# A change to a kernel

A Trainium2 kernel in raw Bass. Each change is traced through the code before it is run; then its result is given, and at the end why.

## The inputs

From the reference program:

~~~python
kernel_name = 'mk_vit_tower_cls_d2_tok_img1024_r4_af2195'
~~~

The reference program's inputs, by name, type and shape:

~~~text
x: float32 [32, 3, 96, 96]
cls_tok: float32 [1, 1, 256]
L0_tok_W: float32 [768, 256]
L0_tok_b: float32 [256]
L0_attn_Wq: float32 [256, 256]
L0_attn_bq: float32 [256]
L0_attn_Wk: float32 [256, 256]
L0_attn_bk: float32 [256]
L0_attn_Wv: float32 [256, 256]
L0_attn_bv: float32 [256]
L0_attn_dist_emb: float32 [511, 16]
L0_attn_Wo: float32 [256, 256]
L0_attn_bo: float32 [256]
L0_attn_ln_gamma: float32 [256]
L0_attn_ln_beta: float32 [256]
L0_ffn_ln1_g: float32 [256]
L0_ffn_ln1_b: float32 [256]
L0_ffn_ln2_g: float32 [256]
L0_ffn_ln2_b: float32 [256]
L0_ffn_Wq: float32 [256, 256]
L0_ffn_bq: float32 [256]
L0_ffn_Wk: float32 [256, 256]
L0_ffn_bk: float32 [256]
L0_ffn_Wv: float32 [256, 256]
L0_ffn_bv: float32 [256]
L0_ffn_Wo: float32 [256, 256]
L0_ffn_bo: float32 [256]
L0_ffn_Wr: float32 [256, 8]
L0_ffn_br: float32 [8]
L0_ffn_e_w1: float32 [8, 256, 1024]
L0_ffn_e_b1: float32 [8, 1024]
L0_ffn_e_w2: float32 [8, 1024, 256]
L0_ffn_e_b2: float32 [8, 256]
L1_attn_Wq: float32 [256, 256]
L1_attn_bq: float32 [256]
L1_attn_Wk: float32 [256, 256]
L1_attn_bk: float32 [256]
L1_attn_Wv: float32 [256, 256]
L1_attn_bv: float32 [256]
L1_attn_Wo: float32 [256, 256]
L1_attn_bo: float32 [256]
L1_attn_m: float32 [16]
L1_ffn_qw: float32 [256, 256]
L1_ffn_qb: float32 [256]
L1_ffn_kw: float32 [256, 64]
L1_ffn_kb: float32 [64]
L1_ffn_vw: float32 [256, 64]
L1_ffn_vb: float32 [64]
L1_ffn_ow: float32 [256, 256]
L1_ffn_ob: float32 [256]
L1_ffn_gate_w: float32 [256, 8]
L1_ffn_w1: float32 [8, 256, 512]
L1_ffn_w2: float32 [8, 512, 256]
L1_ffn_norm1_w: float32 [256]
L1_ffn_norm2_w: float32 [256]
~~~

## The kernel

This version passes the check below. Parts that the changes do not touch are left out, as marked.

~~~python
from contextlib import ExitStack
import numpy as np
import concourse.bass as bass
from concourse import mybir
F32 = mybir.dt.float32
I32, U32 = mybir.dt.int32, mybir.dt.uint32
ALU = mybir.AluOpType
ACT = mybir.ActivationFunctionType
AX = mybir.AxisListType
IMAGES, PER = 32, 3
GROUPS = -(-IMAGES // PER)
PATCH, SIDE = 16, 6
SEQ = SIDE * SIDE + 1
TOK = PER * SEQ
E, HEADS, HD = 256, 16, 16
CT = E // 128
HC = HEADS // CT
PK = 3 * PATCH * PATCH // 128
K0, K1 = (SEQ + 1) // 2, SEQ // 2
HS = SEQ * HEADS
# ... lines 21 to 24 left out
EXPERTS = 8
F0, F1 = 1024, 512
CAPACITY = int(1.25 * IMAGES * SEQ * 2 / EXPERTS)
LAST_REAL = (IMAGES - (GROUPS - 1) * PER) * SEQ
# ... lines 29 to 34 stand in the diff
MASKED = -1e30
ROWS = ["a_bo", "a_g", "a_b", "f_bo", "l_bq", "l_bk", "l_bv", "l_bo", "g_ob", "g_n1", "g_n2"]
COLS = ["a_bq", "a_bk", "a_bv", "f_g1", "f_b1", "f_g2", "f_b2", "f_bq", "f_bk", "f_bv",
# ... lines 38 to 40 left out
def build_tower(nc, A):
    ctx = ExitStack()
    with ctx:
        def sb(name, shape, dtype=F32):
            return ctx.enter_context(nc.sbuf_tensor("sb_" + name, shape, dtype))
        def sem(name):
            return ctx.enter_context(nc.semaphore(name))
        bank = [ctx.enter_context(nc.psum_tensor(f"bank{i}", [128, 512], F32)) for i in range(8)]
        ident = sb("ident", [128, 128])
        head_of_row = sb("head_of_row", [128, HC])
        third_of_head = sb("third_of_head", [TOK, HEADS])
        causal = sb("causal", [TOK, SEQ])
        of_image = sb("of_image", [TOK, PER])
        same_head = sb("same_head", [128, 128])
# ... lines 55 to 67 stand in the diff
        wtok = sb("wtok", [128, PK, E])
        base = sb("base", [TOK, E])
        relq = sb("relq", [128, REL, HC])
        relk = sb("relk", [128, REL, HC])
# ... lines 72 to 79 stand in the diff
        def col(name, c):
# ... lines 81 to 87 stand in the diff
        GATE = sb("GATE", [TOK, GROUPS, EXPERTS])
        slot = sb("slot", [TOK, EXPERTS, GROUPS], U32)
        entry = sb("entry", [TOK, EXPERTS, GROUPS, 2])
        plan_f = sb("plan_f", [1, 2, 3, EXPERTS + 1])
        plan = sb("plan", [1, 2, 3, EXPERTS + 1], I32)
# ... lines 93 to 106 stand in the diff
        SUM_dram = nc.dram_tensor("SUM_dram", [GROUPS * TOK + TILE, E], F32, kind="Internal").ap()
        LIST_dram = [nc.dram_tensor(f"LIST_dram{i}", [EXPERTS * SLOTS[i], 2], F32, kind="Internal").ap()
                     for i in range(2)]
        rel_scratch = {n: nc.dram_tensor("scratch_" + n, [2, TOK, REL * HEADS], F32, kind="Internal").ap()
                       for n in ("q", "k")}
        def of_group(t, g, width=E):
            return t[:, bass.ds(g * width, width)]
        DVE_LINKS = {"rel": 10, "causal": 7, "gqa": 8}
        POOL_LINKS = {"rel": 2, "causal": 2, "gqa": 2}
        def attention(tag, banks, same_buffers=None):
# ... lines 117 to 122 left out
            for n, shape in dict(
                    xin=[TOK, E], h0=[TOK, E], res=[TOK, E], hold=[TOK, E], work=[TOK, E], work2=[TOK, E],
                    xT=[128, CT, TOK], qT=[128, CT, TOK], kT=[128, CT, TOK], qM=[128, CT, PER, TOK],
                    kB=[128, CT, TOK, HC], vB=[TOK, PER, E], sc=[TOK, HS], pr=[TOK, HS],
# ... lines 127 to 131 left out
            for n in ("x3", "xin", "xT_psum", "xT", "qk_psum", "v_psum", "qT", "kT", "qM", "kB", "vB", "s_psum",
                      "shifted", "exped", "probs", "pT_psum", "pT", "c_psum", "cx", "cT_psum", "cT", "o_psum",
                      "stat", "rstd", "stat2", "rstd2", "in2", "bias_in", "done", "dve", "pool"):
                L["s_" + n] = sem(f"{tag}_{n}")
            return L
        a1 = attention("rel", bank[0:4])
# ... lines 138 to 143 stand in the diff
        nT = sb("nT", [128, CT, TOK])
        gT = sb("gT", [128, CT, TOK])
        ln = dict(b=bank[0:4])
        kb_flat = a1["kB"][:].rearrange("p c t h -> p (c t h)")
# ... lines 148 to 154 left out
        for n in ("stat", "rstd", "xin", "xT_psum", "xT", "qkv_psum", "qkv", "squares", "norm2", "norm", "qn",
                  "km", "qT_psum", "qT", "kv_psum", "kv", "cT_psum", "cT", "o_psum", "bias_in", "done", "dve",
                  "pool"):
            ln["s_" + n] = sem("cos_" + n)
        LN_LINKS = 2
        s_const = sem("s_const")
        s_patch = sem("s_patch")
        s_tok = sem("s_tok")
        s_qe_psum = sem("s_qe_psum")
        s_qe = sem("s_qe")
        s_qe_out = [sem(f"s_qe_out{i}") for i in range(2)]
        s_rel_in = sem("s_rel_in")
        s_relsum = sem("s_relsum")
        s_nT_psum = sem("s_nT_psum")
        s_nT = sem("s_nT")
        s_log = sem("s_log")
        s_lg = sem("s_lg")
        s_scale = sem("s_scale")
        s_scale2 = sem("s_scale2")
        s_gT_psum = sem("s_gT_psum")
        s_gT = sem("s_gT")
        s_glog = sem("s_glog")
        s_glg = sem("s_glg")
# ... lines 178 to 184 stand in the diff
        s_tie_listed = sem("s_tie_listed")
# ... lines 186 to 192 stand in the diff
        s_shifted0 = sem("s_shifted0")
        s_y_sum = sem("s_y_sum")
        s_links = sem("s_links")
        RING = 4
# ... lines 197 to 201 left out
        s_fin_stat = sem("s_fin_stat")
        s_fin_rstd = sem("s_fin_rstd")
        s_fin = sem("s_fin")
        s_out = sem("s_out")
        s_fin_pool = sem("s_fin_pool")
        fin = dict(st=sb("fin_st", [TOK, GROUPS, 6]), mv=sb("fin_mv", [TOK, GROUPS, 2]),
                              va=sb("fin_va", [TOK, GROUPS]), rs=sb("fin_rs", [TOK, GROUPS]))
        loads = [(ident, A["c_ident"]), (head_of_row, A["c_head_of_row"]), (third_of_head, A["c_third"]),
# ... lines 210 to 216 stand in the diff
        carriers = [0]
        def idle_element():
            carriers[0] += 1
            return idle[0:1, carriers[0] - 1:carriers[0]]
        def carry_dve():
            nc.vector.memset(idle_element(), 0.0)
        def carry_pool():
# ... lines 224 to 265 stand in the diff
                    .then_inc(s_weights[b], 16)
                eng.dma_start(b_dn[b][:], A["eb2"][bass.ds(e, 1)].rearrange("o n -> (o n)").partition_broadcast(TILE))\
                    .then_inc(s_weights[b], 16)
        @block.sync
        def _(sp):
            for dst, src in loads:
                sp.dma_start(dst[:], src[:]).then_inc(s_const, 16)
            sp.dma_start(rows[:].rearrange("p r e -> p (r e)"),
                         A["rows"].rearrange("r e -> (r e)").partition_broadcast(TOK)).then_inc(s_const, 16)
            sp.dma_start(br0[:], A["br0"].partition_broadcast(TOK)).then_inc(s_const, 16)
            def send_relative(n):
                for i, way in enumerate(("q", "k")):
                    sp.wait_ge(s_qe, 6 * n + 3 * i + 3)
                    dst = rel_scratch[way][0]
                    sp.dma_start(dst, qe[:, i, :]).then_inc(s_qe_out[i], 16)
                for i, way in enumerate(("q", "k")):
                    sp.wait_ge(s_qe_out[i], 16 * (n + 1))
                    src = rel_scratch[way]
                    wide = REL * HEADS
                    for j in range(PER):
# ... lines 286 to 290 left out
                        dst = relb[j * SEQ:(j + 1) * SEQ, i, :]
                        if way == "k":
                            dst = dst.rearrange("p (r h) -> p r h", h=HEADS)
                        sp.dma_start(dst, bass.AP(tensor=src.tensor, offset=at, ap=ap)).then_inc(s_rel_in, 16)
            def relative_block(n, last=False):
                if not last:
                    sp.wait_ge(s_tok, n + 1)
                    at = bass.ds(n + 1, 1)
                    sp.dma_start(patches, A["xT"][at].rearrange("o p k t -> p (o k) t")).then_inc(s_patch, 16)
# ... lines 300 to 305 stand in the diff
            relative_block(GROUPS - 1, last=True)
            def lists(M):
                i_ = M["i"]
                sp.wait_ge(M["s_plan"], 1)
                sp.wait_ge(M["s_listed"], 16 * 2 * GROUPS)
                if M is m0:
                    more = sp.value_load(ties[0:1, 0:1], min_val=0, max_val=EXPERTS * IMAGES * SEQ)
# ... lines 313 to 336 stand in the diff
            def groups_of(t, lo, hi):
                return t[:, lo * E:hi * E].rearrange("t (g e) -> t g e", e=E)
            lists(m0)
# ... lines 340 to 345 stand in the diff
            sp.dma_start(A["out"], H[:]).then_inc(s_out, 16)
            sp.wait_ge(s_out, 16)
        @block.tensor
        def _(pe):
            def transpose_in(L, n):
# ... lines 351 to 354 left out
                last.then_inc(L["s_xT_psum"], 1)
# ... lines 356 to 364 left out
            def project_values(L, n, p):
                pe.wait_ge(L["s_x3"], L["at"] + n + 1)
                for j in range(PER):
                    dst = (L["b"][0][0:TOK, j * E:(j + 1) * E] if j < 2 else L["b"][3][0:TOK, 0:E])
# ... lines 369 to 371 left out
            def scores(L, n):
                pe.wait_ge(L["s_kB"], L["at"] + n + 1)
                pe.wait_ge(L["s_qM"], L["at"] + n + 1)
                for b, (lo, hi) in enumerate(((0, K0), (K0, SEQ))):
                    dst = L["b"][1 + b][0:TOK, 0:(hi - lo) * HEADS].rearrange("p (k h) -> p k h", h=HEADS)
                    for j in range(PER):
                        for c in range(CT):
                            last = nc.tensor.matmul(dst[:, :, c * HC:(c + 1) * HC], L["qM"][:, c, j, :],
                                                    L["kB"][:, c, j * SEQ + lo:j * SEQ + hi, :],
                                                    start=(j == 0 and c == 0), stop=(j == PER - 1 and c == CT - 1),
                                                    skip_group_check=True)
                last.then_inc(L["s_s_psum"], 1)
            def transpose_probs(L, n):
                pe.wait_ge(L["s_probs"], L["at"] + n + 1)
                for t in range(CHUNKS):
                    w = min(HPC * SEQ, HS - t * HPC * SEQ)
                    dst = L["b"][0 if t < 3 else 3][0:w, (t % 3) * TOK:(t % 3 + 1) * TOK]
                    last = nc.tensor.transpose(dst, L["pr"][:, t * HPC * SEQ:t * HPC * SEQ + w], ident[0:TOK, 0:TOK])
                last.then_inc(L["s_pT_psum"], 1)
            def contexts(L, n):
                pe.wait_ge(L["s_pT"], L["at"] + n + 1)
                for j in range(PER):
                    dst = L["b"][1][0:SEQ, j * E:(j + 1) * E] if j < 2 else L["b"][2][0:SEQ, 0:E]
# ... lines 395 to 425 left out
            def distances(n):
                pe.wait_ge(a1["s_qT"], n + 1)
                pe.wait_ge(a1["s_kT"], n + 1)
                for i, (x, table) in enumerate(((a1["qT"], relq), (a1["kT"], relk))):
                    for part in range(3):
# ... lines 431 to 434 left out
                        dst = a1["b"][1 + u % 2][0:TOK, 0:(hi - lo) * HEADS]
                        dst = dst.rearrange("p (r h) -> p r h", h=HEADS)
# ... lines 437 to 502 left out
            def rank(M):
# ... lines 504 to 506 left out
                nc.tensor.matmul(bank[0][0:TOK, 0:n], before[:, :], tmp8[1][:].rearrange(flat), start=True, stop=False)
                nc.tensor.matmul(bank[0][0:TOK, 0:n], ones[:, :], tmp8[2][:].rearrange(flat), start=False, stop=True)
                nc.tensor.matmul(bank[0][0:TOK, n:n + EXPERTS], ones[:, :], tmp8[1][:, GROUPS - 1, :], start=True, stop=False)
                nc.tensor.matmul(bank[0][0:TOK, n:n + EXPERTS], ones[:, :], tmp8[2][:, GROUPS - 1, :], start=False, stop=True)\
                    .then_inc(M["s_rank_psum"], 1)
            def experts(M):
                nf, width = M["nf"], M["width"]
# ... lines 514 to 553 stand in the diff
                if not first:
                    pe.wait_ge(ln["s_done"], n)
                pe.wait_ge(ln["s_xin"], n + 1)
                for c in range(CT):
                    last = nc.tensor.transpose(ln["b"][0][:, c * TOK:(c + 1) * TOK], ln["xin"][:, c * 128:(c + 1) * 128],
                                               ident[0:TOK, 0:TOK])
                last.then_inc(ln["s_xT_psum"], 1)
# ... lines 561 to 639 left out
        def _(act):
            def copy_scaled(L, n, p=None):
                act.wait_ge(L["s_xT_psum"], L["at"] + n + 1)
# ... lines 643 to 646 left out
                for c in range(CT):
                    last = nc.scalar.activation(L["xT"][:, c, :], L["b"][0][:, c * TOK:(c + 1) * TOK], ACT.Identity,
                                                bias=col(p + "_b1", c), scale=col(p + "_g1", c))
                last.then_inc(L["s_xT"], 1)
            def queries_keys(L, n, bq, bk):
                act.wait_ge(L["s_qk_psum"], L["at"] + n + 1)
                for src, dst, bias, s in ((L["b"][1], L["qT"], bq, L["s_qT"]), (L["b"][2], L["kT"], bk, L["s_kT"])):
                    for c in range(CT):
                        last = nc.scalar.activation(dst[:, c, :], src[:, c * TOK:(c + 1) * TOK], ACT.Identity,
                                                    bias=col(bias, c))
# ... lines 657 to 673 left out
            def ctx_T(L, n, bv):
                act.wait_ge(L["s_cT_psum"], L["at"] + n + 1)
                for c in range(CT):
                    last = nc.scalar.activation(L["cT"][:, c, :], L["b"][0][:, c * TOK:(c + 1) * TOK], ACT.Identity,
                                                bias=col(bv, c))
# ... lines 679 to 688 left out
            def normed_T(n, first=False):
                act.wait_ge(s_nT_psum, n + 1)
                for c in range(CT):
                    last = nc.scalar.activation(nT[:, c, :], a2["b"][0][:, c * TOK:(c + 1) * TOK], ACT.Identity,
                                                bias=col("f_b2", c), scale=col("f_g2", c))
                last.then_inc(s_nT, 1)
                act.wait_ge(a2["s_in2"], n + 1)
                act.dma_start(X_dram[bass.ds(n * TOK, TOK)], a2["work2"][:]).then_inc(s_rows, 16)
                act.wait_ge(a2["s_done"], n + 1)
                act.dma_start(SUM_dram[bass.ds(n * TOK, TOK)], of_group(H, n)).then_inc(s_rows, 16)
            act.dma_start(LIST_dram[0], A["c_list0"]).then_inc(s_init, 16)
            act.dma_start(LIST_dram[1], A["c_list1"]).then_inc(s_init, 16)
# ... lines 701 to 733 left out
            nc.scalar.activation(tmp8[1][:], tmp8[0][:], ACT.Exp).then_inc(m0["s_exp"], 1)
            def gelus(M, norm, bias):
# ... lines 736 to 746 stand in the diff
                                                    ACT.Identity if norm else ACT.Copy, **kw)
                    last.then_inc(M["s_x_T"], 1)
                    for f in range(nf):
                        act.wait_ge(M["s_up"], u * nf + f + 1)
# ... lines 751 to 765 stand in the diff
            gelus(m0, True, True)
            nc.scalar.activation(inv_scale[:, 0, :], cols[:, COLS.index("l_m"), :], ACT.Sigmoid)\
                .then_inc(s_scale, 1)
            act.wait_ge(s_scale, 1)
            nc.scalar.activation(inv_scale[:, 1, :], inv_scale[:, 0, :], ACT.Exp, scale=-float(np.log(SEQ)))\
                .then_inc(s_scale2, 1)
            def cos_1(n):
                act.wait_ge(ln["s_xT_psum"], n + 1)
# ... lines 774 to 786 left out
            def src_T(n):
# ... lines 788 to 791 left out
                act.dma_start(X_dram[bass.ds(n * TOK, TOK)], a3["work2"][:]).then_inc(s_rows, 16)
                act.dma_start(SUM_dram[bass.ds(n * TOK, TOK)], a3["work2"][:]).then_inc(s_rows, 16)
# ... lines 794 to 826 left out
            nc.scalar.activation(tmp8[0][:], LOGITS[:], ACT.Sigmoid).then_inc(m1["s_exp"], 1)
            gelus(m1, False, False)
        @block.vector
        def _(dve):
# ... lines 831 to 851 left out
            def causal_pre(n, first=False):
# ... lines 853 to 858 left out
                normed(a2["res"][:], of_group(H, n), a2["mv"][:, 0:1], a2["rs"][:, 0:1]).then_inc(a2["s_xin"], 1)
            def keys(L, n):
                dve.wait_ge(L["s_kT"], L["at"] + n + 1)
                k = L["kT"][:].rearrange("p c t -> p (c t)")
                nc.vector.tensor_tensor(
                    L["kB"][:].rearrange("p c t h -> p (c t) h"), k[:, :, None].to_broadcast([128, CT * TOK, HC]),
                    head_of_row[:, None, :].to_broadcast([128, CT * TOK, HC]), ALU.mult).then_inc(L["s_kB"], 1)
# ... lines 866 to 874 left out
            def shift(L, n, extra):
                dve.wait_ge(L["s_s_psum"], L["at"] + n + 1)
                for b, (lo, hi) in enumerate(((0, K0), (K0, SEQ))):
                    s = L["b"][1 + b][0:TOK, 0:(hi - lo) * HEADS].rearrange("p (k h) -> p k h", h=HEADS)
                    o = L["sc"][:, lo * HEADS:hi * HEADS].rearrange("p (k h) -> p k h", h=HEADS)
                    if extra == "rel":
                        ins = nc.vector.tensor_tensor(o, s, relb[:, 0, lo * HEADS:hi * HEADS]
                                                      .rearrange("p (k h) -> p k h", h=HEADS), ALU.add)
                    elif extra == "causal":
                        ins = nc.vector.tensor_tensor(o, s, causal[:, lo:hi, None].to_broadcast(
# ... lines 885 to 924 left out
            def logits_in(n, s_in, s_done_, src, bias):
                dve.wait_ge(s_in, n + 1)
                dst = LOGITS[:].rearrange("p g e -> p (g e)")[:, bass.ds(n * EXPERTS, EXPERTS)]
# ... lines 928 to 941 left out
            def gqa_post(n):
# ... lines 943 to 952 left out
                nc.vector.scalar_tensor_tensor(a3["work2"][:], a3["work"][:], a3["rs2"][:, 0:1], row("g_n1"),
                                               ALU.mult, ALU.mult).then_inc(a3["s_in2"], 1)
# ... lines 955 to 1010 left out
            dve.wait_ge(m0["s_exp"], 1)
# ... lines 1012 to 1023 left out
            def route(M):
                i_ = M["i"]
                def lk(ins):
                    mlink(ins)
                lk(nc.vector.tensor_scalar(chosen[:, GROUPS - 1, :], chosen[:, GROUPS - 1, :], real[:, 0:1], None, ALU.mult))
                lk(nc.vector.memset(prefix[:, 0, :], 0.0))
                for g in range(1, GROUPS):
                    ins = nc.vector.tensor_tensor(prefix[:, g, :], prefix[:, g - 1, :], chosen[:, g - 1, :], ALU.add)
# ... lines 1032 to 1047 left out
                for k in range(2):
                    ins = entries(lk, k)
                    if k == 0:
                        lk(ins)
                ins.then_inc(M["s_entries"], 1)
                whole = M["tiles"] - 1
                count = bank[0][0:1, n:n + EXPERTS]
                tiles, at, last = (plan_f[0:1, i_, j, :] for j in range(3))
# ... lines 1056 to 1063 stand in the diff
                lk(nc.vector.memset(at[:, 0:1], 0.0))
                if M is m0:
                    lk(nc.vector.tensor_reduce(ties_f[:], count, AX.X, ALU.add))
                    lk(nc.vector.tensor_scalar(ties[:], ties_f[:], -2.0 * IMAGES * SEQ, None, ALU.add))
                for e in range(EXPERTS):
                    lk(nc.vector.tensor_tensor(at[:, e + 1:e + 2], at[:, e:e + 1], tiles[:, e:e + 1], ALU.add))
                nc.vector.tensor_copy(plan[0:1, i_, :, :], plan_f[0:1, i_, :, :]).then_inc(M["s_plan"], 1)
                dve.wait_ge(M["s_plan"], 1)
                if M is m0:
# ... lines 1073 to 1078 left out
                    with dve.If(more > 0):
                        for k in range(2, EXPERTS):
                            ins = entries(tie_link, k)
                            if k < EXPERTS - 1:
                                tie_link(ins)
                        ins.then_inc(s_tie_entries, 1)
# ... lines 1085 to 1108 stand in the diff
            dve.wait_ge(s_back[1], 16)
            def cos_pre(n):
                nc.vector.bn_stats(ln["st"][:], of_group(H, n)).then_inc(ln["s_dve"], 1)
                dve.wait_ge(ln["s_dve"], n * LN_LINKS + 1)
                carry_dve()
                nc.vector.bn_aggr(ln["mv"][:], ln["st"][:]).then_inc(ln["s_stat"], 1)
                dve.wait_ge(ln["s_rstd"], n + 1)
                normed(ln["xin"][:], of_group(H, n), ln["mv"][:, 0:1], ln["rs"][:, 0:1]).then_inc(ln["s_xin"], 1)
# ... lines 1117 to 1144 left out
            def cos_post(n):
                dve.wait_ge(ln["s_o_psum"], n + 1)
                dve.wait_ge(ln["s_bias_in"], n + 1)
                nc.vector.tensor_tensor(of_group(H, n), ln["b"][0][0:TOK, 0:E], ln["hold"][:], ALU.add).then_inc(ln["s_done"], 1)
# ... lines 1149 to 1174 left out
            dve.sem_inc(s_glg, 1)
# ... lines 1176 to 1188 left out
            dve.wait_ge(m1["s_exp"], 1)
# ... lines 1190 to 1226 left out
        def _(pool):
# ... lines 1228 to 1256 left out
                    last = nc.gpsimd.tensor_copy(L["qM"][:, :, j, j * SEQ:(j + 1) * SEQ],
                                                 L["qT"][:, :, j * SEQ:(j + 1) * SEQ])
# ... lines 1259 to 1280 left out
            def add_rows(M):
                i_ = M["i"]
# ... lines 1283 to 1289 left out
                def wait_alone():
                    pool.sem_inc(s_idle, 1)
                pool.wait_ge(m0["s_added"], 16)
                pool.wait_ge(m1["s_added"], 16)
# ... lines 1294 to 1297 left out
                if M is m0:
                    more = pool.value_load(ties[0:1, 0:1], min_val=0, max_val=EXPERTS * IMAGES * SEQ)
                    with pool.If(more > 0):
                        pool.wait_ge(s_tie_entries, 1)
                        for k in range(2, EXPERTS):
                            list_tokens(k, s_tie_listed)
# ... lines 1304 to 1327 stand in the diff
            for i, value in enumerate((EPS, EPS_A, EPS_R)):
                nc.gpsimd.memset(eps[:, i:i + 1], value)
            nc.gpsimd.memset(ones[:], 1.0)
            nc.gpsimd.memset(a2["qM"][:], 0.0)
            nc.gpsimd.memset(a1["qM"][:], 0.0).then_inc(s_zeroed, 1)
# ... lines 1333 to 1374 left out
            def cos_bias(n, first=False):
                if not first:
                    pool.wait_ge(ln["s_done"], n)
                nc.gpsimd.tensor_tensor(ln["hold"][:], of_group(H, n), row("l_bo"), ALU.add).then_inc(ln["s_bias_in"], 1)
# ... lines 1379 to 1427 left out
def _layout(i):
# ... lines 1429 to 1435 left out
    base = np.empty((PER, SEQ, E), f)
# ... lines 1437 to 1439 left out
    a["wtok"] = _by_tile(i["L0_tok_W"])
# ... lines 1441 to 1459 left out
    last = emb.shape[0] // 2
# ... lines 1461 to 1473 left out
    p, t = np.arange(128), np.arange(TOK)
    a["c_ident"] = np.eye(128, dtype=f)
    a["c_head_of_row"] = (p[:, None] // HD == np.arange(HC)).astype(f)
    a["c_third"] = (t[:, None] // SEQ == np.arange(HEADS) % HPC).astype(f)
    a["c_causal"] = np.where(np.arange(SEQ) > t[:, None] % SEQ, f(MASKED), f(0))
    a["c_of_image"] = (t[:, None] // SEQ == np.arange(PER)).astype(f)
# ... lines 1480 to 1487 stand in the diff
    entry[..., 0] = t[:, None, None] + TOK * np.arange(GROUPS)
    a["c_entry"] = entry.view(f)
    for k, n in enumerate(SLOTS):
        empty = np.zeros((EXPERTS * n, 2), np.int32)
        empty[:, 0] = GROUPS * TOK + np.arange(EXPERTS * n) % TILE
# ... lines 1493 to 1496 left out
def kernel(**inputs):
# ... lines 1498 to 1501 left out
    A = {n: nc.dram_tensor("in_" + n, v.shape, mybir.dt.from_np(v.dtype), kind="ExternalInput").ap()
         for n, v in arrays.items()}
    A["out"] = nc.dram_tensor("out", (TOK, GROUPS * E), F32, kind="ExternalOutput").ap()
# ... lines 1505 to 1508 left out
~~~

## The check

Each version is built for the chip and then run in the instruction-level simulator with its race detector on. The run must end, and the outputs must be finite and agree with the reference within bounds. A version can fail by a data race, a semaphore race, a deadlock, NaN or inf, wrong values, a read of memory that it has not written, or a refusal by the build. The simulator fills memory that was never written with NaN and refuses most reads of bytes that still belong to an earlier tile.

## Change 1, to the kernel above

~~~diff
--- before.py
+++ after.py
@@ -29,6 +29,7 @@
 TILE = 128
 TILES = (-(-IMAGES * SEQ // TILE), -(-CAPACITY // TILE))
 AHEAD = 4
+BUFS = 3
 SLOTS = tuple(n * TILE for n in TILES)
 FAR = 2 ** 20
 EPS, EPS_A, EPS_R = 1e-5, 1e-12, 1e-6
@@ -55,13 +56,12 @@
         before = sb("before", [TOK, TOK])
         ones = sb("ones", [TOK, TOK])
         half = sb("half", [TOK, 1])
-        idle = sb("idle", [1, 128])
+        idle = sb("idle", [1, 160])
         eps = sb("eps", [TOK, 3])
         rev8 = sb("rev8", [TOK, EXPERTS])
         slot_base = sb("slot_base", [TOK, 2, EXPERTS])
         real = sb("real", [TOK, 1])
         fulls = sb("fulls", [1, TILES[0] - 1])
-        row_step = sb("row_step", [1, 2, EXPERTS])
         rows = sb("rows", [TOK, len(ROWS), E])
         cols = sb("cols", [128, len(COLS), CT])
         mats = sb("mats", [128, len(MATS), CT, E])
@@ -72,8 +72,8 @@
         wr0 = sb("wr0", [128, CT, EXPERTS])
         wr1 = sb("wr1", [128, CT, EXPERTS])
         br0 = sb("br0", [TOK, EXPERTS])
-        b_up = [sb(f"b_up{i}", [128, F0 // 128]) for i in range(2)]
-        b_dn = [sb(f"b_dn{i}", [TILE, E]) for i in range(2)]
+        b_up = [sb(f"b_up{i}", [128, F0 // 128]) for i in range(BUFS)]
+        b_dn = [sb(f"b_dn{i}", [TILE, E]) for i in range(BUFS)]
         inv_scale = sb("inv_scale", [128, 2, CT])
         def row(name):
             return rows[:, ROWS.index(name), :]
@@ -81,7 +81,8 @@
             return cols[:, COLS.index(name), c:c + 1]
         def mat(name, c, lo=0, hi=E):
             return mats[:, MATS.index(name), c, lo:hi]
-        H = sb("H", [TOK, GROUPS * E])
+        H_all = sb("H", [128, GROUPS * E])
+        H = H_all[0:TOK, :]
         SRC_all = sb("SRC", [128, GROUPS * E])
         SRC = SRC_all[0:TOK, :]
         LOGITS = sb("LOGITS", [TOK, GROUPS, EXPERTS])
@@ -93,14 +94,12 @@
         ties_f = sb("ties_f", [1, 1])
         ties = sb("ties", [1, 1], I32)
         over = sb("over", [1, EXPERTS, TILES[0] - 1])
-        in_list = sb("in_list", [TILE, 2])
-        out_list = sb("out_list", [TILE, 2])
-        x_rows = sb("x_rows", [TILE, E])
+        lists_in = [sb(f"list{i}", [TILE, TILES[0], 2]) for i in range(BUFS)]
+        out_row = sb("out_row", [TILE, 1])
         x_T = sb("x_T", [128, CT, TILE])
-        y_sum = sb("y_sum", [TILE, E])
-        y_rows = sb("y_rows", [TILE, E])
         w_up = [sb(f"w_up{i}", [128, CT * F0]) for i in range(2)]
         w_dn = [sb(f"w_dn{i}", [128, F0 // 128 * E]) for i in range(2)]
+        up3, dn3 = (H_all, SRC_all[:, F1 * CT:]), (SRC_all, SRC_all)
         mid_flat = sb("mid", [128, 2 * REL * HEADS + 2 * HS])
         mid = mid_flat[:, 0:F0 // 128 * TILE].rearrange("p (f t) -> p f t", t=TILE)
         X_dram = nc.dram_tensor("X_dram", [GROUPS * TOK + TILE, E], F32, kind="Internal").ap()
@@ -138,6 +137,10 @@
         a2 = attention("causal", bank[4:8])
         a3 = attention("gqa", bank[4:8], same_buffers=a2)
         s_zeroed = sem("s_zeroed")
+        rows_flat = a1["kB"][:].rearrange("p c t h -> p (c t h)")
+        x_rows = [[rows_flat[:, (2 * i + j) * E:(2 * i + j + 1) * E] for j in range(2)] for i in range(BUFS)]
+        y_flat = a1["qM"][:].rearrange("p c j t -> p (c j t)")
+        y_sum, y_rows = y_flat[:, 0:E], y_flat[:, E:2 * E]
         patches = SRC_all[:, 0:PK * TOK].rearrange("p (k t) -> p k t", t=TOK)
         qe = mid_flat[0:TOK, 0:2 * REL * HEADS].rearrange("p (i r) -> p i r", i=2)
         relb = mid_flat[0:TOK, 2 * REL * HEADS:2 * REL * HEADS + 2 * HS].rearrange("p (i r) -> p i r", i=2)
@@ -178,7 +181,7 @@
         s_rows = sem("s_rows")
         s_idle = sem("s_idle")
         s_init = sem("s_init")
-        s_weights = [sem(f"s_weights{i}") for i in range(2)]
+        s_weights = [sem(f"s_weights{i}") for i in range(BUFS)]
         s_back = [sem(f"s_back{i}") for i in range(2)]
         s_tie_links = sem("s_tie_links")
         s_tie_entries = sem("s_tie_entries")
@@ -186,7 +189,7 @@
         def mixture(i, width):
             M = dict(i=i, tag=f"moe{i}", width=width, nf=width // 128, tiles=TILES[i], slots=SLOTS[i])
             for n in ("exp", "chosen", "rank_psum", "plan", "entries", "listed", "up", "act",
-                      "in_list", "x_rows", "xT_psum", "x_T", "down", "out_list", "y", "added"):
+                      "list", "x_rows", "xT_psum", "x_T", "down", "y", "added"):
                 M["s_" + n] = sem(f"moe{i}_{n}")
             return M
         m0, m1 = mixture(0, F0), mixture(1, F1)
@@ -210,7 +213,7 @@
                  (causal, A["c_causal"]), (of_image, A["c_of_image"]), (same_head, A["c_same_head"]),
                  (before, A["c_before"]), (rev8, A["c_rev8"]),
                  (slot_base, A["c_slot_base"]), (real, A["c_real"]), (fulls, A["c_fulls"]),
-                 (row_step, A["c_row_step"]), (entry, A["c_entry"]), (base, A["base"]), (wtok, A["wtok"]),
+                 (entry, A["c_entry"]), (base, A["base"]), (wtok, A["wtok"]),
                  (cols, A["cols"]), (relq, A["relq"]), (relk, A["relk"]), (wr0, A["wr0"]), (wr1, A["wr1"]),
                  (mats, A["mats"])]
         N_LOADS = len(loads) + 2
@@ -224,42 +227,62 @@
             nc.gpsimd.tensor_tensor(idle_element(), half[0:1, :], half[0:1, :], ALU.add)
         def carry_pe(free):
             nc.tensor.matmul(free[0:1, 0:1], ident[:, 0:1], ident[:, 0:1], start=True, stop=True)
-        def walk(eng, M, tile, expert=None):
+        def walk(eng, M, tile, unroll=False):
             i_ = M["i"]
-            with eng.Fori(0, EXPERTS // 2) as i:
-                for b in range(2):
-                    e = 2 * i + b
-                    n = eng.value_load(plan[0:1, i_, 0, bass.ds(e, 1)], min_val=1, max_val=M["tiles"])
-                    at = eng.value_load(plan[0:1, i_, 1, bass.ds(e, 1)], min_val=0, max_val=M["tiles"] * EXPERTS)
-                    if expert:
-                        expert(i, b, e, at)
-                    tile(i, b, e, 0, at)
-                    for t in range(1, min(AHEAD, M["tiles"])):
-                        with eng.If(n > t):
-                            tile(i, b, e, t, at + t)
-                    if M["tiles"] > AHEAD:
-                        with eng.If(n > AHEAD):
-                            with eng.Fori(AHEAD, M["tiles"]) as t:
+            def expert(i, b):
+                e = BUFS * i + b
+                if b > 1:
+                    e = nc.s_assert_within(e, 0, EXPERTS - 1)
+                n = eng.value_load(plan[0:1, i_, 0, bass.ds(e, 1)], min_val=1, max_val=M["tiles"])
+                at = eng.value_load(plan[0:1, i_, 1, bass.ds(e, 1)], min_val=0, max_val=M["tiles"] * EXPERTS)
+                tile(i, b, e, 0, 0, at)
+                for t in range(1, min(AHEAD, M["tiles"])):
+                    with eng.If(n > t):
+                        tile(i, b, e, t, t % 2, at + t)
+                if M["tiles"] > AHEAD:
+                    with eng.If(n > AHEAD):
+                        if unroll:
+                            for t in range(AHEAD, M["tiles"]):
                                 with eng.If(n > t):
-                                    tile(i, b, e, t, at + t)
+                                    tile(i, b, e, t, t % 2, at + t)
+                        else:
+                            with eng.Fori(AHEAD, M["tiles"], 2) as t:
+                                for k in range(2):
+                                    with eng.If(n > t + k):
+                                        tile(i, b, e, t + k, k, at + (t + k))
                                 eng.nop()
-                            eng.nop()
+                        eng.nop()
+            with eng.Fori(0, -(-EXPERTS // BUFS)) as i:
+                for b in range(BUFS):
+                    if b < EXPERTS % BUFS:
+                        expert(i, b)
+                    else:
+                        with eng.If(i < EXPERTS // BUFS):
+                            expert(i, b)
+                eng.nop()
+        def is_first(t):
+            return isinstance(t, int) and t == 0
         def tiles_so_far(eng, M):
             return eng.value_load(plan[0:1, M["i"], 1, EXPERTS:EXPERTS + 1], min_val=EXPERTS,
                                   max_val=M["tiles"] * EXPERTS)
         def after_first(eng, i, b, t, what):
-            if b == 0 and isinstance(t, int) and t == 0:
+            if b == 0 and is_first(t):
                 with eng.If(i > 0):
                     what()
             else:
                 what()
         block = ctx.enter_context(nc.Block())
         LOADS = (4, 2)
-        def weights_there(M, i):
-            return 16 * (LOADS[0] * (i + 1) if M is m0 else LOADS[0] * EXPERTS // 2 + LOADS[1] * (i + 1))
+        def weights_there(M, i, b):
+            before_ = 0 if M is m0 else LOADS[0] * len(range(b, EXPERTS, BUFS))
+            return 16 * (before_ + LOADS[M["i"]] * (i + 1))
+        def up_of(M, b):
+            return w_up[b] if b < 2 else up3[M["i"]]
+        def down_of(M, b):
+            return w_dn[b] if b < 2 else dn3[M["i"]]
         def load_expert(eng, M, e, b):
             up, down = (A["e_w1"], A["e_w2"]) if M is m0 else (A["g_w1"], A["g_w2"])
-            for dst, src in ((w_up[b][:, 0:CT * M["width"]], up), (w_dn[b][:, 0:M["nf"] * E], down)):
+            for dst, src in ((up_of(M, b)[:, 0:CT * M["width"]], up), (down_of(M, b)[:, 0:M["nf"] * E], down)):
                 eng.dma_start(dst, src[bass.ds(e, 1)].rearrange("o p n -> p (o n)")).then_inc(s_weights[b], 16)
             if M is m0:
                 eng.dma_start(b_up[b][:], A["eb1"][bass.ds(e, 1)].rearrange("o p n -> p (o n)"))\
@@ -300,6 +323,7 @@
                 send_relative(n)
             sp.dma_start(patches, A["xT"][0]).then_inc(s_patch, 16)
             load_expert(sp, m0, 0, 0)
+            load_expert(sp, m0, 1, 1)
             relative_block(0)
             with sp.Fori(1, GROUPS - 1) as n:
                 relative_block(n)
@@ -313,24 +337,18 @@
                     with sp.If(more > 0):
                         sp.wait_ge(s_tie_listed, 16 * (EXPERTS - 2) * GROUPS)
                     sp.nop()
-                def out_of(u, slot_):
-                    sp.wait_ge(M["s_added"], 16 * u)
-                    sp.dma_start(out_list[:], LIST_dram[i_][bass.ds(slot_, TILE)]).then_inc(M["s_out_list"], 16)
-                def tile(i, b, e, t, u):
-                    sp.wait_ge(M["s_xT_psum"], u + 1)
-                    sp.dma_start(in_list[:], LIST_dram[i_][bass.ds(e * M["slots"] + t * TILE, TILE)])\
-                        .then_inc(M["s_in_list"], 16)
-                    def before_it():
-                        if isinstance(t, int) and t == 0:
-                            out_of(u, sp.value_load(plan[0:1, i_, 2, bass.ds(e, 1)], min_val=0,
-                                                    max_val=EXPERTS * M["slots"] - TILE))
-                        else:
-                            out_of(u, e * M["slots"] + (t - 1) * TILE)
-                    after_first(sp, i, b, t, before_it)
+                def tile(i, b, e, t, parity, u):
+                    if is_first(t):
+                        with sp.If(i > 0):
+                            at = sp.value_load(plan[0:1, i_, 1, bass.ds(nc.s_assert_within(e - 2, 1, EXPERTS - 1), 1)],
+                                               min_val=0, max_val=M["tiles"] * EXPERTS)
+                            sp.wait_ge(M["s_added"], 16 * (at + 1))
+                            sp.sem_inc(s_idle, 1)
+                        sp.dma_start(lists_in[b][:, 0:M["tiles"], :],
+                                     LIST_dram[i_][bass.ds(e * M["slots"], M["slots"])]
+                                     .rearrange("(t p) w -> p t w", p=TILE)).then_inc(M["s_list"], 16)
                 walk(sp, M, tile)
                 u = tiles_so_far(sp, M)
-                out_of(u, sp.value_load(plan[0:1, i_, 2, EXPERTS:EXPERTS + 1], min_val=0,
-                                        max_val=EXPERTS * M["slots"] - TILE))
                 sp.wait_ge(M["s_added"], 16 * (u + 1))
             def sum_rows(lo, hi):
                 return SUM_dram[lo * TOK:hi * TOK].rearrange("(g t) e -> t g e", t=TOK)
@@ -340,6 +358,7 @@
             sp.dma_start(groups_of(H, 0, 1), sum_rows(0, 1)).then_inc(s_back[0], 16)
             sp.dma_start(groups_of(H, 1, GROUPS), sum_rows(1, GROUPS)).then_inc(s_back[1], 16)
             load_expert(sp, m1, 0, 0)
+            load_expert(sp, m1, 1, 1)
             lists(m1)
             sp.dma_start(groups_of(SRC, 0, GROUPS), sum_rows(0, GROUPS)).then_inc(s_back[0], 16)
             sp.wait_ge(s_fin, GROUPS)
@@ -514,40 +533,39 @@
                 pe.wait_ge(M["s_plan"], 1)
                 def down(u, f, b):
                     pe.wait_ge(M["s_act"], RING + u * nf + f + 1)
-                    return nc.tensor.matmul(bank[5][:, 0:E], mid[:, f, :], w_dn[b][:, f * E:(f + 1) * E],
+                    return nc.tensor.matmul(bank[5][:, 0:E], mid[:, f, :], down_of(M, b)[:, f * E:(f + 1) * E],
                                             start=(f == 0), stop=(f == nf - 1))
                 def tail(u, b):
                     down(u, nf - 2, b)
                     down(u, nf - 1, b).then_inc(M["s_down"], 1)
-                def tile(i, b, e, t, u):
+                def tile(i, b, e, t, parity, u):
                     pe.wait_ge(M["s_x_rows"], 16 * (u + 1))
                     carry_pe(bank[4])
                     pe.wait_ge(M["s_x_T"], u + 1)
                     carry_pe(bank[4])
                     for c in range(CT):
-                        last = nc.tensor.transpose(bank[4][:, c * TILE:(c + 1) * TILE], x_rows[:, c * 128:(c + 1) * 128],
-                                                   ident[:, :])
+                        last = nc.tensor.transpose(bank[4][:, c * TILE:(c + 1) * TILE],
+                                                   x_rows[b][parity][:, c * 128:(c + 1) * 128], ident[:, :])
                     last.then_inc(M["s_xT_psum"], 1)
-                    start = isinstance(t, int) and t == 0
-                    after_first(pe, i, b, t, lambda: tail(u - 1, 1 - b if start else b))
-                    if start:
-                        pe.wait_ge(s_weights[b], weights_there(M, i))
+                    after_first(pe, i, b, t, lambda: tail(u - 1, (b - 1) % BUFS if is_first(t) else b))
+                    if is_first(t):
+                        pe.wait_ge(s_weights[b], weights_there(M, i, b))
                     pe.wait_ge(M["s_x_T"], u + 2)
                     for f in range(nf):
                         pe.wait_ge(M["s_act"], RING + u * nf + f - 3)
                         for c in range(CT):
                             at = c * width + f * 128
-                            last = nc.tensor.matmul(bank[f % RING][:, 0:TILE], w_up[b][:, at:at + 128], x_T[:, c, :],
+                            last = nc.tensor.matmul(bank[f % RING][:, 0:TILE], up_of(M, b)[:, at:at + 128], x_T[:, c, :],
                                                     start=(c == 0), stop=(c == CT - 1))
                         last.then_inc(M["s_up"], 1)
                         if f == 2:
                             pe.wait_ge(M["s_y"], u + 1)
                         if f >= 2:
                             down(u, f - 2, b)
-                pe.sem_inc(M["s_xT_psum"], 1)
+                pe.sem_inc(M["s_xT_psum"], 2)
                 pe.sem_inc(M["s_down"], 1)
                 walk(pe, M, tile)
-                tail(tiles_so_far(pe, M) - 1, 1)
+                tail(tiles_so_far(pe, M) - 1, (EXPERTS - 1) % BUFS)
             rank(m0)
             experts(m0)
             def cos_block_1(n, first=False):
@@ -736,11 +754,10 @@
                 nf = M["nf"]
                 act.sem_inc(M["s_act"], RING)
                 act.wait_ge(M["s_plan"], 1)
-                def tile(i, b, e, t, u):
-                    start = isinstance(t, int) and t == 0
-                    if start and bias:
-                        act.wait_ge(s_weights[b], weights_there(M, i))
-                    act.wait_ge(M["s_xT_psum"], u + 2)
+                def tile(i, b, e, t, parity, u):
+                    if is_first(t) and bias:
+                        act.wait_ge(s_weights[b], weights_there(M, i, b))
+                    act.wait_ge(M["s_xT_psum"], u + 3)
                     for c in range(CT):
                         kw = dict(bias=col("f_b2", c), scale=col("f_g2", c)) if norm else {}
                         last = nc.scalar.activation(x_T[:, c, :], bank[4][:, c * TILE:(c + 1) * TILE],
@@ -751,15 +768,15 @@
                         kw = dict(bias=b_up[b][:, f:f + 1]) if bias else {}
                         nc.scalar.activation(mid[:, f, :], bank[f % RING][:, 0:TILE], ACT.Gelu, **kw)\
                             .then_inc(M["s_act"], 1)
-                        if f == 2 and start:
+                        if f == 2 and is_first(t):
                             def load_next():
                                 act.wait_ge(M["s_down"], u + 1)
                                 act.wait_ge(M["s_y"], u + 1)
-                                load_expert(act, M, nc.s_assert_within(e + 1, 1, EXPERTS - 1), 1 - b)
-                            if b == 0:
+                                load_expert(act, M, nc.s_assert_within(e + 2, 2, EXPERTS - 1), (b + 2) % BUFS)
+                            if b == BUFS - 1:
                                 load_next()
                             else:
-                                with act.If(i < EXPERTS // 2 - 1):
+                                with act.If(i < EXPERTS // BUFS):
                                     load_next()
                 act.sem_inc(M["s_x_T"], 1)
                 walk(act, M, tile)
@@ -1056,8 +1073,7 @@
                 lk(nc.vector.tensor_tensor(over[:, :, 0:whole], count[:, :, None].to_broadcast([1, EXPERTS, whole]),
                                            fulls[:, None, 0:whole].to_broadcast([1, EXPERTS, whole]), ALU.is_gt))
                 lk(nc.vector.tensor_reduce(tiles[:, 0:EXPERTS], over[:, :, 0:whole], AX.X, ALU.add))
-                lk(nc.vector.scalar_tensor_tensor(last[:, 1:EXPERTS + 1], tiles[:, 0:EXPERTS], float(TILE),
-                                                  row_step[:, i_, :], ALU.mult, ALU.add))
+                lk(nc.vector.tensor_copy(last[:, 1:EXPERTS + 1], tiles[:, 0:EXPERTS]))
                 lk(nc.vector.tensor_scalar(tiles[:, 0:EXPERTS], tiles[:, 0:EXPERTS], 1.0, None, ALU.add))
                 lk(nc.vector.memset(tiles[:, EXPERTS:EXPERTS + 1], 0.0))
                 lk(nc.vector.memset(last[:, 0:1], 0.0))
@@ -1085,24 +1101,36 @@
                         dve.wait_ge(s_tie_entries, 1)
                     dve.nop()
             def weigh(M, bias):
-                def out_of(u, b):
+                def out_of(u, b, t):
                     dve.wait_ge(M["s_down"], u + 1)
-                    dve.wait_ge(M["s_out_list"], 16 * u)
+                    carry_dve()
+                    dve.wait_ge(M["s_added"], 16 * u)
+                    carry_dve()
+                    entry_ = lists_in[b][:].rearrange("p t w -> p (t w)")
+                    nc.vector.tensor_copy(out_row[:].bitcast(U32), entry_[:, bass.ds(t * 2, 1)].bitcast(U32))
                     src = bank[5][:, 0:E]
                     if bias:
                         nc.vector.tensor_tensor(y_sum[:], src, b_dn[b][:], ALU.add).then_inc(s_y_sum, 1)
                         dve.wait_ge(s_y_sum, u)
                         src = y_sum[:]
-                    nc.vector.tensor_scalar(y_rows[:], src, out_list[:, 1:2], None, ALU.mult).then_inc(M["s_y"], 1)
-                def tile(i, b, e, t, u):
-                    start = isinstance(t, int) and t == 0
-                    after_first(dve, i, b, t, lambda: out_of(u, 1 - b if start else b))
-                    if start and bias:
-                        dve.wait_ge(s_weights[b], weights_there(M, i))
+                    nc.vector.tensor_scalar(y_rows[:], src, entry_[:, bass.ds(t * 2 + 1, 1)], None, ALU.mult)\
+                        .then_inc(M["s_y"], 1)
+                def last_of(e):
+                    return dve.value_load(plan[0:1, M["i"], 2, e:e + 1] if isinstance(e, int) else
+                                          plan[0:1, M["i"], 2, bass.ds(e, 1)], min_val=0, max_val=M["tiles"] - 1)
+                def tile(i, b, e, t, parity, u):
+                    if is_first(t):
+                        after_first(dve, i, b, t, lambda: out_of(u, (b - 1) % BUFS, last_of(e)))
+                        dve.wait_ge(M["s_list"], 16 * (BUFS * i + b + 1))
                         carry_dve()
+                        if bias:
+                            dve.wait_ge(s_weights[b], weights_there(M, i, b))
+                            carry_dve()
+                    else:
+                        out_of(u, b, t - 1)
                 dve.sem_inc(M["s_y"], 1)
                 walk(dve, M, tile)
-                out_of(tiles_so_far(dve, M), 1)
+                out_of(tiles_so_far(dve, M), (EXPERTS - 1) % BUFS, last_of(EXPERTS))
             route(m0)
             weigh(m0, True)
             dve.wait_ge(s_back[0], 16)
@@ -1304,24 +1332,31 @@
                     pool.nop()
                 pool.wait_ge(s_rows, 32 * GROUPS * (i_ + 1))
                 def out_of(u):
-                    pool.wait_ge(M["s_y"], u + 1)
+                    pool.wait_ge(M["s_y"], u)
                     wait_alone()
                     pool.indirect_dma_start(
-                        out=SUM_dram, out_offset=bass.IndirectOffsetOnAxis(ap=out_list[:, 0:1].bitcast(U32), axis=0),
+                        out=SUM_dram, out_offset=bass.IndirectOffsetOnAxis(ap=out_row[:, 0:1].bitcast(U32), axis=0),
                         in_=y_rows[:], in_offset=None, compute_op=ALU.add, bounds_check=GROUPS * TOK + TILE - 1,
                         oob_is_err=True).then_inc(M["s_added"], 16)
-                def tile(i, b, e, t, u):
-                    pool.wait_ge(M["s_in_list"], 16 * (u + 1))
-                    wait_alone()
+                def tile(i, b, e, t, parity, u):
+                    if is_first(t):
+                        pool.wait_ge(M["s_list"], 16 * (BUFS * i + b + 1))
+                        wait_alone()
                     pool.wait_ge(M["s_xT_psum"], u + 1)
                     wait_alone()
                     pool.indirect_dma_start(
-                        out=x_rows[:], out_offset=None, in_=X_dram,
-                        in_offset=bass.IndirectOffsetOnAxis(ap=in_list[:, 0:1].bitcast(U32), axis=0))\
+                        out=x_rows[b][parity][:], out_offset=None, in_=X_dram,
+                        in_offset=bass.IndirectOffsetOnAxis(ap=lists_in[b][:, t, 0:1].bitcast(U32), axis=0))\
                         .then_inc(M["s_x_rows"], 16)
-                    after_first(pool, i, b, t, lambda: out_of(u))
-                walk(pool, M, tile)
-                out_of(tiles_so_far(pool, M))
+                    if t < 2 and b < 2:
+                        with pool.If(u > 1):
+                            out_of(u)
+                    else:
+                        out_of(u)
+                walk(pool, M, tile, unroll=True)
+                u = tiles_so_far(pool, M)
+                out_of(u)
+                out_of(u + 1)
             pool.dma_start(X_dram[GROUPS * TOK:], A["c_spare"]).then_inc(m0["s_added"], 16)
             pool.dma_start(SUM_dram[GROUPS * TOK:], A["c_spare"]).then_inc(m1["s_added"], 16)
             nc.gpsimd.memset(half[:], -0.5)
@@ -1480,8 +1515,8 @@
     a["c_same_head"] = (p[:, None] // HD == p // HD).astype(f)
     a["c_before"] = (t[:, None] < t).astype(f)
     expert = np.arange(EXPERTS)
-    a["c_row_step"] = np.stack([expert * n for n in SLOTS]).astype(f)[None]
-    a["c_slot_base"] = np.broadcast_to(a["c_row_step"] - f(FAR), (TOK, 2, EXPERTS))
+    first_slot = np.stack([expert * n for n in SLOTS]).astype(f)
+    a["c_slot_base"] = np.broadcast_to(first_slot - f(FAR), (TOK, 2, EXPERTS))
     a["c_real"] = (t[:, None] < LAST_REAL).astype(f)
     a["c_fulls"] = (np.arange(1, TILES[0]) * TILE).astype(f)[None]
     entry = np.zeros((TOK, EXPERTS, GROUPS, 2), np.int32)
~~~

### Trace

1. Hunks in order.
 - `BUFS = 3`; `idle` grows from 128 to 160; `row_step` goes.
 - `b_up` and `b_dn` become three deep.
 - `H` becomes rows 0 to 110 of `H_all`.
 - `lists_in` (three whole expert lists) and `out_row` replace `in_list` and `out_list`.
 - The third weight set `up3, dn3` lies in `H_all` and `SRC_all`.
 - `x_rows` (3x2) lies in a1's `kB`; `y_sum` and `y_rows` lie in a1's `qM`.
 - `s_weights` becomes three semaphores; `s_list` replaces `s_in_list` and `s_out_list`.
 - `walk` takes three experts per trip and a tile parity.
 - SP preloads expert 1 and loads lists per expert.
 - PE's `s_xT_psum` head start becomes 2, and ACT waits `u + 3`.
 - ACT prefetches expert e+2.
 - The plan's third row becomes the last tile index.
 - DVE copies `out_row`; Pool scatters one tile later and unrolls.
 - The host drops `c_row_step`.

2. Sizes. SEQ=37, TOK=111, GROUPS=11, TILES=(10, 3), SLOTS=(1280, 384). `kB` has 2*111*8 = 1776 columns against 6*256 = 1536 needed. `qM` has 2*3*111 = 666 against 512. `H_all` has 2816 columns against CT*F0 = 2048. For m0, `dn3` needs 2048 of `SRC_all`'s 2816. For m1, down takes columns 0:1024 and up takes 1024:2048 of `SRC_all`, so they are disjoint. All have 128 partitions. `lists_in` rows have 20 words; `t * 2 + 1` reaches 19 at t=9. Every shape fits.

3. `walk`. `Fori(0, 3)` with b in 0..2 gives e=0..8; b=2 runs under `i < 2`, so e is 0..7. For m0, t is 4, 6, 8 with k in 0, 1, which covers 4..9. On Pool t is a Python int, so `lists_in[b][:, t, 0:1]` is static and `t < 2` is legal. This closes.

4. Weights. At expert e, ACT loads e+2 into `(b + 2) % BUFS`. Experts 0, 1, 3, 4 pass `i < 2`; b=2 gives e=2 and 5. So 2..7 are loaded once each. The old user of that buffer is e-1, whose last tile is u-1. `s_down >= u + 1`, with a head start of 1, means downs 0..u-1 are finished. `s_y >= u + 1` does the same for `b_dn`. `before_` for m1 is 4*3, 4*3, 4*2, matching experts (0,3,6), (1,4,7), (2,5). One load set per semaphore is outstanding at a time, and the wait asks for its whole total. This closes.

5. Is H still being sent to `SUM_dram` when expert 2's weights land in it? Pool's gather follows `pool.wait_ge(s_rows, 32 * GROUPS * (i_ + 1))`. PE follows the gather, and ACT follows `s_xT_psum`. The store has therefore finished. H is reloaded after SP's `s_added >= 16 * (u + 1)`, which is after all scatters. Before m0 `SRC_all` holds `patches`, whose reads stand in left-out lines; the printed lines show no later value there.

6. Scatter counts. Pool's `out_of(u)` waits `s_y >= u`; with head start 1 that is outputs 0..u-2, so it scatters tile u-2. It runs for u>1, then for U and U+1: U scatters in all. DVE's `out_of(u)` handles tile u-1 and waits `s_added >= 16 * u`, which is the initial 16 plus scatters 0..u-2. Single `y_rows` and `out_row` are therefore free when written. `out_row` is published by the later `s_y` increment on the same in-order engine. This closes.

7. Deadlock? Gather u needs `s_xT_psum >= u + 1`, head start 2, so transposes through u-2. PE tile u-1 at f=2 needs y of u-2, which needs scatter u-3. Pool does that in its tile u-1, after gather u-1, which needs only transposes through u-3. Nothing waits forward. The gather overwrites `x_rows[b][parity]`, whose last earlier tile, if any, is at least two tiles back, already transposed. This closes.

8. `lists_in` reuse. For i>0, SP reads the start tile of e-2 and waits for 16*(at+1), meaning every scatter through expert e-3. That was the last user of buffer b, so its data is safe.

9. The completion counts of those list loads. SP's tile does nothing but this:
 `with sp.If(i > 0): ... sp.wait_ge(M["s_added"], ...)`, then `sp.dma_start(lists_in[b]...).then_inc(M["s_list"], 16)`.
 In trip i=0 the `If` is skipped for b=0, 1 and 2. Tiles t>=1 issue nothing. So the loads of experts 0, 1 and 2 go out back to back with no wait, all adding to the one `s_list`.
 Pool then does `pool.wait_ge(M["s_list"], 16 * (BUFS * i + b + 1))`, that is 16 for expert 0 while up to 48 can arrive; DVE waits likewise.
 Does queue order rescue this? The Trainium skill's DMA page says a DMA's 16 comes from engines that finish independently, that completion is not FIFO per issuing engine, and that with two DMAs in flight on one semaphore the lower wait can pass on the later DMA's increments. It asks for one semaphore per in-flight slot. The answer is therefore no. A value of 16 can mix increments from lists 0, 1 and 2.

10. Did the earlier version keep this apart? The old `in_list` load waited `s_xT_psum >= u + 1`, so one was in flight at a time. Where two SP loads are waited separately, the code has separate semaphores: `s_back[0]` and `s_back[1]`, and `s_qe_out[i]`. `s_const` and `s_listed` are waited, where shown, as totals. `s_list` breaks that pattern.

11. `s_x_rows`. Gather u+1 now needs only transposes through u-1, so gather u may still be in flight; the step between is scatter u-2, which does not wait for gather u either. PE's `pe.wait_ge(M["s_x_rows"], 16 * (u + 1))` can then be met partly by gather u+1. Formerly the head start of 1 required transpose u first, which made gathers serial. This is the same fault a second time.

12. `idle` count. DVE carriers in the changed code: m0 has 18 tile bodies plus one final, two each, plus 6, making 44; m1 has 9 plus one, two each, plus 3, making 23. That is 67 against 2 before, with 32 more columns. The earlier total depends on left-out calls, so this stays open.

13. `s_idle` is now raised by SP as well as Pool. No printed line waits on it, so no wait can be confused.

14. Weighing. Data flow, buffers and counts hold. The first fault met is `s_list`: on every schedule three list loads can be outstanding when Pool waits for 16 at expert 0. `s_x_rows` follows it. Both are waits that different increments can meet, so a semaphore race is expected. The remaining doubts are whether the detector treats loads on one queue as ordered, and the `idle` total.

Verdict before the run: it fails with a semaphore race (chance of passing: 23 in 100).

### Result

The version failed with a semaphore race.

~~~text
SemaphoreRace: DVE (I-6386) waits for semaphore $224 moe0_list >= 16, which can be met by SP (I-232) (incremented it to 16) and also by SP (I-334) (incremented it to 32): on hardware the wait may pass after either.
~~~

## Trying a fix

Step 9 found this: `moe0_list` is `M["s_list"]`, I-232 and I-334 are two SP list loads, and DVE's `>= 16` is expert 0's wait. SP must see load e-1 landed before issuing load e. Step 11's `s_x_rows` needs the same between gathers; neither costs a semaphore.

~~~diff
--- before.py
+++ after.py
@@ -345,4 +345,5 @@
                             sp.wait_ge(M["s_added"], 16 * (at + 1))
                             sp.sem_inc(s_idle, 1)
+                        sp.wait_ge(M["s_list"], 16 * (BUFS * i + b))
                         sp.dma_start(lists_in[b][:, 0:M["tiles"], :],
                                      LIST_dram[i_][bass.ds(e * M["slots"], M["slots"])]
@@ -1343,4 +1344,6 @@
                         pool.wait_ge(M["s_list"], 16 * (BUFS * i + b + 1))
                         wait_alone()
+                    pool.wait_ge(M["s_x_rows"], 16 * u)
+                    wait_alone()
                     pool.wait_ge(M["s_xT_psum"], u + 1)
                     wait_alone()
~~~

Each later increment of `s_list` or `s_x_rows` is now ordered after all that an earlier wait counted, so no wait can be met by two different loads. Both new waits ask only for an earlier transfer, so they add no cycle. Three buffers and the two-tile head start remain. The risks are the first waits, for zero, extra registers, and a fault in left-out uses of `kB`, `qM`, H or SRC that the race hid. A pass is more likely than not. Chance of passing: 72 in 100.

The patched version passed the check.

The pass confirms that ordering list loads and gathers clears the reported race; neither hunk was tested alone, and the patched version was not run on a chip. It cures the fault, since each increment now follows those that an earlier wait counted. It gives up all overlap between list loads, which separate semaphores per buffer would allow, and overlap between gathers. The three buffers and the prefetch of expert e+2 stay.

## Why change 1 failed

The rule is in the Trainium skill's DMA page: a DMA's 16 comes from engines that finish independently, so two DMAs in flight on one semaphore can meet the lower wait together. The old `in_list` load was protected by `sp.wait_ge(M["s_xT_psum"], u + 1)`. By that page a run on a chip could go wrong too (not tried): list rows that have not landed could be used as offsets.

The trace in hindsight. The forecast was right. Steps 9 and 10 decided it and hold, though step 10 counts the `s_qe_out` transfers among loads: they are stores to `rel_scratch`. Step 11's second fault, overlapping gathers on `s_x_rows`, is not in the message; the patched version orders them as well, so no run shows that fault alone. The result settles step 14's doubt for this wait: the increments of two loads on one SP queue are not taken as ordered. Step 12's 67 carriers against 2 recount correctly, and the patched version passes with `idle` at 160 columns, so the open total fits. Step 5's remark on the reads of SRC before m0 and step 12's earlier total rested on left-out lines.

To carry over. When a per-tile DMA load becomes a prefetch into several buffers, count how many loads can be in flight on its semaphore at each wait. Where a wait counts only some of them, give each in-flight buffer its own semaphore, or restore a wait between loads; a wait for the total of all of them is safe. Do the same for any gather whose head start was raised.
